# A change to a kernel

A Trainium2 kernel in raw Bass. Each change is traced through the code before it is run; then its result is given, and at the end why.

## The inputs

From the reference program:

~~~python
kernel_name = 'mk_sandwich_d1_jaxref_r4_c83c6a'
~~~

The reference program's inputs, by name, type and shape:

~~~text
L0_attn_x: float32 [1, 4096, 512]
L0_attn_A_log: float32 [512, 16]
L0_attn_D_skip: float32 [512]
L0_attn_W_x: float32 [512, 96]
L0_attn_W_dt: float32 [64, 512]
L0_attn_b_dt: float32 [512]
L0_ffn_gate_w: float32 [512, 8]
L0_ffn_w1: float32 [8, 512, 2048]
L0_ffn_b1: float32 [8, 2048]
L0_ffn_w2: float32 [8, 2048, 512]
L0_ffn_b2: float32 [8, 512]
L0_ffn_wd: float32 [8, 512, 32]
L0_ffn_wu: float32 [8, 32, 512]
L0_ffn_sw1: float32 [512, 2048]
L0_ffn_sb1: float32 [2048]
L0_ffn_sw2: float32 [2048, 512]
L0_ffn_sb2: float32 [512]
L0_ffn_swd: float32 [512, 32]
L0_ffn_swu: float32 [32, 512]
~~~

## The kernel

This version passes the check below. Parts that the changes do not touch are left out, as marked.

~~~python
from contextlib import ExitStack
import concourse.bass as bass
from concourse import mybir
F32 = mybir.dt.float32
F32R = mybir.dt.float32r
I32 = mybir.dt.int32
ALU = mybir.AluOpType
ACT = mybir.ActivationFunctionType
AXX = mybir.AxisListType.X
P = 128
T, D = 4096, 512
NS, RANK = 16, 64
DT = D // P
CH = 512
CT = CH // P
NCH = T // CH
NT = T // P
E, K = 8, 2
CAP = int(T * 1.25 / E)
SLOTS = K * CAP
FF, LR = 4 * D, 32
FC = FF // P
# ... lines 23 to 27 left out
def pass_gate(eng, sem, value, gate):
    after(eng, sem, value)
    eng.sem_inc(gate, 1)
def in_pairs(eng, body, first, last, peel=1):
# ... lines 32 to 34 left out
    with eng.Fori(first + peel, last) as i:
# ... lines 36 to 41 left out
def staged(eng, *stages):
# ... lines 43 to 48 left out
    for c in range(NCH, NCH + max(lag for lag, _ in stages)):
# ... lines 50 to 52 left out
def prepare(nc, sem, const, x, A_log, D_skip, W_x, W_dt, b_dt, dt_d, dtx_d, bc_d, skip_d):
    ident, A_neg, eps = const["ident"], const["A_neg"], const["eps"]
    NX = RANK + 2 * NS
    with ExitStack() as ctx:
        def sb(name, shape, dt=F32):
            return ctx.enter_context(nc.sbuf_tensor(name, shape, dt))
        def two(name, shape):
            return [sb(f"{name}{q}", shape) for q in range(2)]
        wx = sb("wx", [P, DT, NX])
        wdt = sb("wdt", [RANK, D])
        bdt = sb("bdt", [P, DT])
        alog = sb("alog", [P, DT, NS])
        dbc = sb("dbc", [P, D])
        xin, xn, xnT = two("xin", [P, CT, D]), two("xn", [P, CT, D]), two("xnT", [P, DT, CH])
        st, mv = two("st", [P, CT, 6]), two("mv", [P, CT, 2])
        sd, rstd, nmr = two("sd", [P, CT]), two("rstd", [P, CT]), two("nmr", [P, CT])
        xpT = two("xpT", [NX, CH])
        au = two("au", [P, DT, CH])
        w1 = two("w1", [P, DT, CH])
        lg = two("lg", [P, DT, CH])
        rz = two("rz", [P, DT, CH])
        dx = two("dx", [P, DT, CH])
        sk = two("sk", [P, CT, D])
        psT = [ctx.enter_context(nc.psum_tensor(f"a_psT{q}", [P, CH], F32)) for q in range(2)]
        psX = ctx.enter_context(nc.psum_tensor("a_psX", [P, CH], F32))
        psZ = ctx.enter_context(nc.psum_tensor("a_psZ", [P, DT, CH], F32))
# ... lines 79 to 87 left out
        g_sp, g_pool, g_dve = (sem(f"a_gate_{n}") for n in ("sp", "pool", "dve"))
# ... lines 89 to 92 left out
        def _(sp):
            def load(i, q):
                c = i * 2 + q
                pass_gate(sp, s_xn, (c - 1) * CT, g_sp)
                sp.dma_start(xin[q][:, :, :], x[bass.ds(c * CH, CH), :].rearrange("(t p) d -> p t d", p=P))\
                    .then_inc(s_xin[q], 16)
            def store(i, q):
                c = i * 2 + q
                cols = bass.ds(c * CH, CH)
                pass_gate(sp, s_xpT, c + 1, g_sp)
                sp.dma_start(bc_d[:, cols], xpT[q][RANK:NX, :]).then_inc(s_out[q], 16)
                pass_gate(sp, s_sk, (c + 1) * CT, g_sp)
                sp.dma_start(skip_d[bass.ds(c * CH, CH), :].rearrange("(t p) d -> p t d", p=P), sk[q][:, :, :])\
                    .then_inc(s_out[q], 16)
                pass_gate(sp, s_dt, c + 1, g_sp)
                sp.dma_start(dt_d[:, :, cols].rearrange("a p t -> p a t"), lg[q][:, :, :]).then_inc(s_out[q], 16)
                pass_gate(sp, s_dx, c + 1, g_sp)
# ... lines 110 to 116 left out
        def _(pool):
            nc.gpsimd.memset(ident[:, :], 0.0).then_inc(s_ident0, 1)
            nc.gpsimd.memset(eps[:, :], EPS).then_inc(s_eps, 1)
            pool.wait_ge(s_ident0, 1)
            nc.gpsimd.affine_select(out=ident[:, :], in_=ident[:, :], compare_op=ALU.not_equal, fill=1.0,
# ... lines 122 to 129 left out
            def rest(i, q):
                c = i * 2 + q
                pool.wait_ge(s_d, c + 1)
                nc.gpsimd.tensor_tensor(au[q][:, :, :], au[q][:, :, :], w1[q][:, :, :], ALU.subtract).then_inc(s_n, 1)
# ... lines 134 to 138 left out
        def _(act):
# ... lines 140 to 159 left out
            def project(i, q):
# ... lines 161 to 164 left out
                nc.scalar.copy(xpT[q][:, :], psX[0:NX, :]).then_inc(s_xpT, 1)
# ... lines 166 to 180 left out
        def _(dve):
# ... lines 182 to 184 left out
            def stats(i, q):
# ... lines 186 to 190 left out
                for t in range(CT):
                    pass_gate(dve, s_st, c * CT + t + 1, g_dve)
# ... lines 193 to 233 left out
        def _(pe):
            pe.wait_ge(s_ident, 1)
            pe.wait_ge(s_w, 64)
            def body(i, q):
                c = i * 2 + q
                pe.wait_ge(s_xn, (c + 1) * CT)
                for d in range(DT):
                    after(pe, s_xnT, c * DT + d - 1)
                    for t in range(CT):
                        last = nc.tensor.transpose(psT[d % 2][:, t * P:(t + 1) * P],
                                                   xn[q][:, t, d * P:(d + 1) * P], ident[:, :])
                    last.then_inc(s_xT, 1)
                after(pe, s_xpT, c)
                for d in range(DT):
                    pe.wait_ge(s_xnT, c * DT + d + 1)
                    last = nc.tensor.matmul(psX[0:NX, :], wx[:, d, :], xnT[q][:, d, :],
                                            start=(d == 0), stop=(d == DT - 1))
                last.then_inc(s_xp, 1)
                pe.wait_ge(s_xpT, c + 1)
                after(pe, s_rz, c * DT)
                for d in range(DT):
                    last = nc.tensor.matmul(psZ[:, d, :], wdt[:, d * P:(d + 1) * P], xpT[q][0:RANK, :],
                                            start=True, stop=True)
                last.then_inc(s_z, 1)
            staged(pe, (1, body))
def scan(nc, sem, const, x, dt_d, dtx_d, bc_d, skip_d, x1_d):
    ident, A_neg, eps, mv1 = const["ident"], const["A_neg"], const["eps"], const["mv_x1"]
    NU = NS * DT
    NU_, NH_, NP_ = 3, 6, 6
    with ExitStack() as ctx:
        def sb(name, shape, dt=F32):
            return ctx.enter_context(nc.sbuf_tensor(name, shape, dt))
        def two(name, shape):
            return [sb(f"{name}{q}", shape) for q in range(2)]
        dts, dtx = two("dts", [P, DT, CH]), two("dtxs", [P, DT, CH])
        Bs = two("Bs", [NS, CH])
        Cb = two("Cb", [P, NS, CH])
        skp, xr = two("skp", [P, CT, D]), two("xr", [P, CT, D])
# ... lines 272 to 276 left out
        ys = sb("ys", [P, CT, D])
        yo = two("yo", [P, CT, D])
# ... lines 279 to 283 left out
        psY = [ctx.enter_context(nc.psum_tensor(f"b_psY{t}", [P, D], F32)) for t in range(CT)]
# ... lines 285 to 295 left out
        def _(sp):
            def load(i, q):
                c = i * 2 + q
                cols = bass.ds(c * CH, CH)
                pass_gate(sp, s_p, (c - 1) * NU, g_sp)
# ... lines 301 to 304 left out
                if not (isinstance(i, int) and i == 0):
                    store(i - 1, q)
                    pass_gate(sp, s_out[q], i * 16, g_sp)
                rows = bass.ds(c * CH, CH)
                sp.dma_start(skp[q][:, :, :], skip_d[rows, :].rearrange("(t p) d -> p t d", p=P))\
                    .then_inc(s_pl[q], 16)
                sp.dma_start(xr[q][:, :, :], x[rows, :].rearrange("(t p) d -> p t d", p=P)).then_inc(s_pl[q], 16)
            def store(i, q):
                c = i * 2 + q
                pass_gate(sp, s_x1, (c + 1) * CT, g_sp)
# ... lines 315 to 322 left out
        def _(act):
# ... lines 324 to 328 left out
            def keep(c, k):
                act.wait_ge(s_h, c * NU + k + 1)
                nc.scalar.copy(carry[:, k:k + 1], h[(k % NH_)][:, CH - 1:CH]).then_inc(s_ca, 1)
# ... lines 332 to 358 left out
        def _(dve):
# ... lines 360 to 377 left out
            def take(c, q):
# ... lines 379 to 381 left out
                for t in range(CT):
                    nc.vector.tensor_tensor(ys[:, t, :], psY[t][:, :], skp[q][:, t, :], ALU.add).then_inc(s_ys, 1)
# ... lines 384 to 387 left out
            def aggregate(c):
                after(dve, s_sd, c)
                pass_gate(dve, s_st, (c + 1) * CT, g_dve)
# ... lines 391 to 407 left out
            def aggregate_x1(c):
                pass_gate(dve, s_st2, (c + 1) * CT, g_dve)
# ... lines 410 to 445 left out
        def _(pool):
            nc.gpsimd.memset(sel[:, :, :], 0.0).then_inc(s_sel0, 1)
            pool.wait_ge(s_sel0, 1)
            nc.gpsimd.affine_select(out=sel[:, :, :], in_=sel[:, :, :], compare_op=ALU.not_equal, fill=1.0,
                                    base=0, pattern=[[-1, NS], [0, P]], channel_multiplier=1).then_inc(s_sel, 1)
            def body(i, q):
                c = i * 2 + q
                pool.wait_ge(s_ld[q], (i + 1) * 64)
                for k in range(NU):
                    g = c * NU + k
                    pool.wait_ge(s_h, g + 1)
                    if k >= NP_:
                        pool.wait_ge(s_y, g - NP_ + 1)
                    else:
                        after(pool, s_y, c * NU)
                    nc.gpsimd.tensor_tensor(pr[k % NP_][:, :], h[k % NH_][:, :], Cb[q][:, k // DT, :], ALU.mult)\
                        .then_inc(s_p, 1)
            in_pairs(pool, body, 0, NCH // 2)
        @block.tensor
        def _(pe):
            pe.wait_ge(s_sel, 1)
            def spread(c, q, n):
                if n >= 2:
                    pe.wait_ge(s_u, c * NU + (n - 1) * DT)
                else:
                    after(pe, s_u, c * NU)
                nc.tensor.matmul(psB[n % 2][:, :], sel[:, n, :], Bs[q][:, :], start=True, stop=True).then_inc(s_bb, 1)
            def body(i, q):
                c = i * 2 + q
                pe.wait_ge(s_ld[q], (i + 1) * 64)
                spread(c, q, 0)
                spread(c, q, 1)
                for k in range(NU):
                    n, d = k // DT, k % DT
                    if k == 0:
                        after(pe, s_ys, c * CT)
                    pe.wait_ge(s_p, c * NU + k + 1)
                    for t in range(CT):
                        last = nc.tensor.matmul(psY[t][:, d * P:(d + 1) * P], pr[k % NP_][:, t * P:(t + 1) * P],
                                                ident[:, :], start=(k == 0), stop=(k == NU - 1),
                                                skip_group_check=True)
                    last.then_inc(s_y, 1)
                    if d == DT - 1 and n + 2 < NS:
                        spread(c, q, n + 2)
            in_pairs(pe, body, 0, NCH // 2)
J = FC + 1
BT = 4
SB = T // (BT * P)
# ... lines 494 to 499 stand in the diff
PICKED = 4 + 6 * K
LEAD, TRAIL = 3, 2
def experts(nc, sem, const, w, x1_d, xt_d, sh_d, y_d):
    ident, eps, mv1 = const["ident"], const["eps"], const["mv_x1"]
    wgt, row_g = const["wgt"], const["row_g"]
    with ExitStack() as ctx:
        def sb(name, shape, dt=F32, where=ctx):
            return where.enter_context(nc.sbuf_tensor(name, shape, dt))
# ... lines 508 to 514 stand in the diff
        hl = [sb(f"hl{q}", [P, 512], F32R) for q in range(2)]
        raw = [sb(f"raw{q}", [P, 512]) for q in range(RING)]
        xrow = [sb(f"xrow{q}", [P, D]) for q in range(2)]
        yst = [sb(f"yst{q}", [P, D]) for q in range(2)]
        b2bc = sb("b2bc", [P, D])
        lg = sb("lg", [P, NT, E])
        b1T = sb("b1T", [P, (E + 1) * FC])
        b1e = sb("b1e", [P, FC])
        graw = sb("graw", [P, DT, E])
        rs1, nm1 = sb("rs1", [P, NT]), sb("nm1", [P, NT])
        slot_tok = sb("slot_tok", [P, E * ST])
        idx = sb("idx", [P, ST], I32)
        rt = ExitStack()
        OH = sb("OH", [P, K, NT, E], F32, rt)
        RA = sb("RA", [P, K, NT, E], F32, rt)
        RB = sb("RB", [P, K, NT, E], F32, rt)
        U, ones = sb("U", [P, P], F32, rt), sb("ones", [P, P], F32, rt)
        m8, r8, w8 = sb("m8", [P, NT], F32, rt), sb("r8", [P, NT], F32, rt), sb("w8", [P, E], F32, rt)
        mx, pos = sb("mx", [P, K, NT], F32, rt), sb("pos", [P, K, NT], F32, rt)
        tok, tok_f = sb("tok", [P, NT], I32, rt), sb("tok_f", [P, NT], F32, rt)
        count_i = RA[:, :, :, :].rearrange("p k t e -> p (k t e)").bitcast(I32)[:, 0:P]
        count_f = U
        late = RB[:, 1, :, :].rearrange("p t e -> p (t e)").bitcast(I32)
        row_i = late[:, 0:K * NT].rearrange("p (k t) -> p k t", k=K)
        hl_i = late[:, K * NT:3 * K * NT].rearrange("p (h k t) -> p h k t", h=2, k=K)
        hl_f = RA[:, :, :, :].rearrange("p k t e -> p (k t e)")[:, 0:2 * K * NT]\
            .rearrange("p (h k t) -> p h k t", h=2, k=K)
        rt.close()
        X.append((sb("Xch", [P, DT, 256], F32R), sb("Xcl", [P, DT, 256], F32R)))
        low1 = [xrow[0][:, k * P:(k + 1) * P] for k in range(HOT)]
        high1 = [xrow[1][:, k * P:k * P + E * ST] for k in range(HOT)]
        psH = [ctx.enter_context(nc.psum_tensor(f"c_psH{q}", [P, 512], F32)) for q in range(2)]
        psT = [ctx.enter_context(nc.psum_tensor(f"c_psT{q}", [P, DT, P], F32)) for q in range(2)]
        psY = [ctx.enter_context(nc.psum_tensor(f"c_psY{t}", [P, D], F32)) for t in range(BT)]
        s_raw = [sem(f"c_raw{q}") for q in range(RING)]
        s_xrow = [sem(f"c_xrow{q}") for q in range(2)]
        s_xg = [sem(f"c_gathered{q}") for q in range(2)]
        s_xts = [sem(f"c_xt_stored{q}") for q in range(2)]
        s_yst = [sem(f"c_y_stored{q}") for q in range(2)]
        s_whi, s_wlo, s_pad, s_gin, s_ghi, s_glo = (
            sem(f"c_{n}") for n in ("weights_hi", "weights_lo", "pad", "gate_in", "gate_hi", "gate_lo"))
        s_bin, s_bt, s_b1, s_b2, s_sd, s_rs, s_nm = (
            sem(f"c_{n}") for n in ("b1_in", "b1_turned", "b1", "b2", "std", "rstd", "nmr"))
        s_norm, s_T, s_xhi, s_xlo = (sem(f"c_{n}") for n in ("normed", "turned", "x_hi", "x_lo"))
        s_mm1, s_gelu, s_hhi, s_hlo, s_mm2, s_yev = (
            sem(f"c_{n}") for n in ("hidden", "gelu", "h_hi", "h_lo", "mm2", "y_out"))
        s_lT, s_lP, s_lg = (sem(f"c_{n}") for n in ("logits_T", "logits_turned", "logits"))
        s_rc, s_v, s_ex, s_cum, s_rows, s_low, s_high, s_add, s_idx = (
            sem(f"c_{n}") for n in ("router_consts", "router_step", "router_exp", "cumulated",
                                    "rows", "low_one_hot", "high_one_hot", "slots_added", "expert_slots"))
        s_cf, s_st = sem("c_counts"), sem("c_slot_tokens")
        s_b1e = sem("c_b1_expert")
        g_sp, g_pool, g_pe, g_act, g_dve = (sem(f"c_gate_{n}") for n in ("sp", "pool", "pe", "act", "dve"))
        block = ctx.enter_context(nc.Block("experts"))
        def shared(b):
            return dict(B=b, t0=b * BT, th=b * (BT // 2), n=BT, gathered=False)
        def expert(e, k):
            o, n = EB[k]
            return dict(B=e * 3 + SB + k, t0=e * ST + NT + o, th=e * (ST // 2) + (NT + o) // 2, n=n,
                        gathered=True)
        X_OF = (2, 0, 1)
        def piece(wset, w_):
            W1, W2, WD, WU = wset
            r = raw[w_ % RING]
# ... lines 579 to 594 stand in the diff
            def at(a):
                return a[bass.ds(e, 1), :, :].rearrange("o r c -> (o r) c")
            return at(w["w1"]), at(w["w2"]), at(w["wd"]), at(w["wu"])
        SHARED_W = (w["sw1"], w["sw2"], w["swd"], w["swu"])
        y_v = y_d.rearrange("(e j p) d -> e p j d", e=E, j=ST)
        @block.sync
        def _(sp):
# ... lines 602 to 608 stand in the diff
                    load_chunk(s, wset, j)
            def row_in(b, t):
                at, q = shared(b), t % 2
                pass_gate(sp, s_T, at["t0"] + t - 1, g_sp)
                pass_gate(sp, s_xts[q], (at["th"] + t // 2) * 16, g_sp)
                sp.dma_start(xrow[q][:, :], x1_d[bass.ds(b * (BT * P) + t * P, P), :]).then_inc(s_xrow[q], 16)
            def row_out(b, t):
                q = t % 2
                pass_gate(sp, s_norm, b * BT + t + 1, g_sp)
                sp.dma_start(xt_d[bass.ds(b * (BT * P) + t * P, P), :], xrow[q][:, :]).then_inc(s_xts[q], 16)
            def rows(b):
                for t in range(BT):
                    row_in(b, t)
                    row_out(b, t)
            def store(at, dest):
                for t in range(at["n"]):
                    pass_gate(sp, s_yev, at["t0"] + t + 1, g_sp)
                    sp.dma_start(dest(t), yst[t % 2][:, :]).then_inc(s_yst[t % 2], 16)
            def store_shared(b):
                store(shared(b), lambda t: sh_d[bass.ds(b * (BT * P) + t * P, P), :])
            def store_expert(e, k):
                store(expert(e, k), lambda t: y_v[bass.ds(e, 1), :, EB[k][0] + t, :].rearrange("o p d -> (o p) d"))
            def bias2(e, at):
                pass_gate(sp, s_yev, at["t0"], g_sp)
                sp.dma_start(b2bc[:, :], w["b2"][bass.ds(e, 1), :].rearrange("o d -> (o d)").partition_broadcast(P))\
                    .then_inc(s_b2, 16)
            sp.dma_start(raw[0][:, 0:P], w["b1"].rearrange("e (c p) -> (e c) p", p=P)).then_inc(s_bin, 16)
            sp.dma_start(raw[1][0:FC, 0:P], w["sb1"].rearrange("(c p) -> c p", p=P)).then_inc(s_bin, 16)
            sp.dma_start(b2bc[:, :], w["sb2"].partition_broadcast(P)).then_inc(s_b2, 16)
            sp.dma_start(graw[:, :, :], w["gate"].rearrange("(a p) e -> p a e", p=P)).then_inc(s_gin, 16)
            rows(0)
            sp.wait_ge(s_bt, 2)
            for j in range(J):
                load_chunk(0, SHARED_W, j)
                if j - 2 in FRONT:
                    row_in(1, FRONT.index(j - 2))
                if j - 4 in FRONT:
                    row_out(1, FRONT.index(j - 4))
            row_out(1, BT - 1)
            with sp.Fori(1, SB - 1) as b:
                store_shared(b - 1)
                rows(b + 1)
            store_shared(SB - 2)
            load_pieces(1, weights_of(0))
            store_shared(SB - 1)
            bias2(0, expert(0, 0))
            store_expert(0, 0)
            store_expert(0, 1)
            def steady(e):
                load_pieces(e + 1, weights_of(e))
                store_expert(e - 1, 2)
                bias2(e, expert(e, 0))
                store_expert(e, 0)
                store_expert(e, 1)
            with sp.Fori(1, E) as e:
                steady(e)
            store_expert(E - 1, 2)
            for q in range(2):
                sp.wait_ge(s_yst[q], (NT + E * ST) // 2 * 16)
                sp.wait_ge(s_xts[q], NT // 2 * 16)
# ... lines 669 to 676 stand in the diff
            def convert_chunk(s, j, old=None):
                for w_ in pieces_of(j):
                    convert(s, w_, None if old is None else old["B"] * J + j + 1)
            def normalise(b, t):
                at = shared(b)
                pass_gate(act, s_xrow[t % 2], (at["th"] + t // 2 + 1) * 16, g_act)
                col = b * BT + t
                nc.scalar.activation(xrow[t % 2][:, :], xrow[t % 2][:, :], ACT.Identity,
                                     bias=nm1[:, bass.ds(col, 1)], scale=rs1[:, bass.ds(col, 1)]).then_inc(s_norm, 1)
            def x_hi(at, xb, used, t):
                act.wait_ge(s_T, at["t0"] + t + 1)
                if used is not None:
                    after(act, s_mm1, used)
                nc.scalar.copy(X[xb][0][:, :, t * P:(t + 1) * P], psT[t % 2][:, :, :]).then_inc(s_xhi, 1)
            def run(at, b1, logits=False, nxt=None, wset=None, lead=False, extra=None):
                G, n = at["B"] * J, at["n"]
                for j in range(J):
                    if lead and j + LEAD < J:
                        convert_chunk(0, j + LEAD)
                    if nxt and nxt[3] and j + 1 in FRONT:
                        nxt[3](FRONT.index(j + 1))
# ... lines 698 to 706 stand in the diff
                        nc.scalar.activation(h32[:, 0:n * P], psH[j % 2][:, 0:n * P], ACT.Gelu,
                                             bias=b1[:, j - 1:j]).then_inc(s_gelu, 1)
                    if nxt and j - 1 in FRONT and FRONT.index(j - 1) < nxt[0]["n"]:
                        x_hi(*nxt[:3], FRONT.index(j - 1))
                    if extra and j in extra:
                        extra[j]()
                    if wset is not None and j >= TRAIL:
                        convert_chunk(wset, j - TRAIL, at)
                if wset is not None:
                    for j in range(J - TRAIL, J):
                        convert_chunk(wset, j, at)
# ... lines 718 to 724 stand in the diff
                x_hi(shared(0), 0, None, t)
            act.wait_ge(s_bt, 1)
            nc.scalar.copy(b1T[:, 0:E * FC], psH[0][:, 0:E * FC]).then_inc(s_b1, 1)
            act.wait_ge(s_bt, 2)
            nc.scalar.copy(b1T[:, E * FC:], psH[1][:, 0:FC]).then_inc(s_b1, 1)
            act.wait_ge(s_b1, 2)
            for j in range(LEAD):
                convert_chunk(0, j)
            def shared_block(b, q, **more):
                run(shared(b), b1T[:, E * FC:], logits=True,
                    nxt=(shared(b + 1), 1 - q, b * J, lambda t: normalise(b + 1, t)), **more)
            shared_block(0, 0, lead=True)
            with act.Fori(0, SB // 2 - 1) as i:
                shared_block(i * 2 + 1, 1)
                shared_block(i * 2 + 2, 0)
            def exponentials():
                act.wait_ge(s_v, 2)
                nc.scalar.activation(lg[:, :, :], lg[:, :, :], ACT.Exp).then_inc(s_ex, 1)
            run(shared(SB - 1), b1T[:, E * FC:], logits=True, wset=1, extra={2: exponentials})
            for t in range(EB[0][1]):
                x_hi(expert(0, 0), X_OF[0], None, t)
            def expert_blocks(e, last=False):
                def nxt(e_, k):
                    return (expert(e_, k), X_OF[k], (expert(e_, k)["B"] - 2) * J, None)
                pass_gate(act, s_gelu, expert(e, 0)["B"] * J, g_act)
                nc.scalar.copy(b1e[:, :], b1T[:, bass.ds(e * FC, FC)]).then_inc(s_b1e, 1)
                act.wait_ge(s_b1e, e + 1)
                run(expert(e, 0), b1e, nxt=nxt(e, 1))
                run(expert(e, 1), b1e, nxt=nxt(e, 2))
                if last:
                    run(expert(e, 2), b1e)
                else:
                    run(expert(e, 2), b1e, nxt=nxt(e + 1, 0), wset=e + 2)
            with act.Fori(0, E - 1) as e:
                expert_blocks(e)
            expert_blocks(E - 1, last=True)
        @block.gpsimd
# ... lines 762 to 768 stand in the diff
                at = expert(e, k)
                pass_gate(pool, s_T, at["t0"] + t - 1, g_pool)
                nc.gpsimd.indirect_dma_start(
                    out=xrow[t % 2][:, :], out_offset=None, in_=xt_d[:, :],
                    in_offset=bass.IndirectOffsetOnAxis(ap=idx[:, EB[k][0] + t:EB[k][0] + t + 1], axis=0),
                    bounds_check=T - 1).then_inc(s_xg[t % 2], 16)
            def slots(e):
                pass_gate(pool, s_idx, e + 1, g_pool)
            nc.gpsimd.memzero(L1h[:, :, :]).then_inc(s_pad, 1)
            nc.gpsimd.memzero(L1l[:, :, :]).then_inc(s_pad, 1)
            nc.gpsimd.memset(U[:, :], 1.0).then_inc(s_rc, 1)
            nc.gpsimd.memset(ones[:, :], 1.0).then_inc(s_rc, 1)
            nc.gpsimd.iota(tok[:, :], [[P, NT]], base=0, channel_multiplier=1).then_inc(s_rc, 1)
            nc.gpsimd.iota(count_i, [[1, P]], base=0, channel_multiplier=0).then_inc(s_rc, 1)
            for e in range(E):
                nc.gpsimd.memset(w8[:, e:e + 1], float(E - e)).then_inc(s_rc, 1)
            pool.wait_ge(s_rc, 4 + E)
# ... lines 786 to 792 stand in the diff
            for j in range(J):
                lows(1, j)
            for q in range(2):
                pool.wait_ge(s_xts[q], NT // 2 * 16)
            slots(0)
            for t in range(EB[0][1]):
                gather(0, 0, t)
            def steady(e, last=False):
                for k in (1, 2):
                    for t in range(EB[k][1]):
                        gather(e, k, t)
                if last:
                    return
                slots(e + 1)
                for t in range(EB[0][1]):
                    gather(e + 1, 0, t)
                for j in range(J):
                    lows(e + 2, j)
            with pool.Fori(0, E - 1) as e:
                steady(e)
            steady(E - 1, last=True)
        @block.vector
        def _(dve):
            def x_lo(at, xb, t):
                dve.wait_ge(s_xhi, at["t0"] + t + 1)
                cols = slice(t * P, (t + 1) * P)
                nc.vector.tensor_tensor(X[xb][1][:, :, cols], psT[t % 2][:, :, :], X[xb][0][:, :, cols].bitcast(F32),
                                        ALU.subtract).then_inc(s_xlo, 1)
# ... lines 821 to 834 stand in the diff
                                              psH[0][:, 0:BT * E].rearrange("p (t e) -> p t e", e=E)).then_inc(s_lg, 1)
                    if nxt and j - 1 in FRONT and FRONT.index(j - 1) < nxt[0]["n"]:
                        x_lo(*nxt, FRONT.index(j - 1))
                    if extra and j in extra:
                        for part in extra[j]:
                            part()
                dve.wait_ge(s_mm2, G + J)
                dve.wait_ge(s_b2, bias_count)
                for t in range(n):
                    after(dve, s_yst[t % 2], (at["th"] + t // 2) * 16)
                    nc.vector.tensor_tensor(yst[t % 2][:, :], psY[t][:, :], b2bc[:, :], ALU.add).then_inc(s_yev, 1)
            count = [0]
            def step(ins):
                count[0] += 1
                ins.then_inc(s_v, 1)
                dve.wait_ge(s_v, count[0])
            def over_e(a):
                return a.unsqueeze(2).to_broadcast([P, NT, E])
            v = nc.vector
            w8b = w8[:, :].unsqueeze(1).to_broadcast([P, NT, E])
            def less_max():
                dve.wait_ge(s_lg, SB)
                dve.wait_ge(s_rc, 5 + E)
                v.tensor_copy(tok_f[:, :], tok[:, :]).then_inc(s_cf, 1)
                step(v.tensor_reduce(m8[:, :], lg[:, :, :], AXX, ALU.max))
                step(v.tensor_tensor(lg[:, :, :], lg[:, :, :], over_e(m8[:, :]), ALU.subtract))
            def probabilities():
                dve.wait_ge(s_ex, 1)
                step(v.tensor_reduce(m8[:, :], lg[:, :, :], AXX, ALU.add))
                step(v.reciprocal(r8[:, :], m8[:, :]))
                step(v.tensor_tensor(lg[:, :, :], lg[:, :, :], over_e(r8[:, :]), ALU.mult))
            def pick(k):
                step(v.tensor_reduce(wgt[:, k, :], lg[:, :, :], AXX, ALU.max))
                step(v.tensor_tensor(RB[:, k, :, :], lg[:, :, :], over_e(wgt[:, k, :]), ALU.is_equal))
                step(v.tensor_tensor(RB[:, k, :, :], RB[:, k, :, :], w8b, ALU.mult))
                step(v.tensor_reduce(mx[:, k, :], RB[:, k, :, :], AXX, ALU.max))
                step(v.tensor_tensor(OH[:, k, :, :], RB[:, k, :, :], over_e(mx[:, k, :]), ALU.is_equal))
                if k + 1 < K:
                    step(v.scalar_tensor_tensor(lg[:, :, :], OH[:, k, :, :], -2.0, lg[:, :, :], ALU.mult, ALU.add))
                else:
                    assert count[0] == PICKED
            def totals():
                dve.wait_ge(s_cum, 1)
                v.tensor_copy(count_f[:, :], count_i).then_inc(s_cf, 1)
                dve.wait_ge(s_cf, 2)
                step(v.tensor_copy(RB[:, :, :, :].rearrange("p k t e -> p (k t e)"),
# ... lines 881 to 884 left out
            def places():
                step(v.tensor_tensor(RA[:, :, :, :], RA[:, :, :, :], RB[:, :, :, :], ALU.subtract))
# ... lines 887 to 910 left out
            def expert_slots(e):
                pass_gate(dve, s_T, expert(e, 0)["t0"], g_dve)
# ... lines 913 to 945 left out
            def expert_blocks(e, last=False):
                run(expert(e, 0), (e + 2) * 16, nxt=(expert(e, 1), X_OF[1]))
                run(expert(e, 1), (e + 2) * 16, nxt=(expert(e, 2), X_OF[2]))
                if not last:
                    expert_slots(e + 1)
                run(expert(e, 2), (e + 2) * 16, nxt=None if last else (expert(e + 1, 0), X_OF[0]))
            with dve.Fori(0, E - 1) as e:
                expert_blocks(e)
            expert_blocks(E - 1, last=True)
        @block.tensor
        def _(pe):
            def turn(at, t):
                if at["gathered"]:
                    pe.wait_ge(s_xg[t % 2], (at["th"] - NT // 2 + t // 2 + 1) * 16)
                else:
                    pe.wait_ge(s_norm, at["t0"] + t + 1)
                after(pe, s_xlo, at["t0"] + t - 1)
                for d in range(DT):
                    last = nc.tensor.transpose(psT[t % 2][:, d, :], xrow[t % 2][:, d * P:(d + 1) * P], ident[:, :])
                last.then_inc(s_T, 1)
            def products(out, pairs):
                n = 3 * len(pairs)
                i = 0
                for (ah, al), (bh, bl) in pairs:
                    for a, b in ((ah, bh), (ah, bl), (al, bh)):
                        last = nc.tensor.matmul(out, a, b, start=(i == 0), stop=(i == n - 1))
                        i += 1
                return last
            def run(at, xb, s, logits=False, nxt=None, extra=None):
                G, n = at["B"] * J, at["n"]
                Xh, Xl = X[xb]
                cols = slice(0, n * P)
                def up(j):
                    pe.wait_ge(s_wlo, s * PIECES + (4 if j == 0 else 4 + 2 * j))
                    after(pe, s_gelu, G + j - 1 if j >= 2 else G)
                    if j == 0:
                        pe.wait_ge(s_xlo, at["t0"] + n)
                        wh, wl = L1h, L1l
                        if logits:
                            pe.wait_ge(s_glo, 1)
                    else:
                        wh, wl = W1h[:, j - 1, :, :], W1l[:, j - 1, :, :]
                    if logits and j == 2:
                        pe.wait_ge(s_lg, at["B"] + 1)
                    products(psH[j % 2][:, cols], [((wh[:, d, :], wl[:, d, :]), (Xh[:, d, cols], Xl[:, d, cols]))
                                                   for d in range(DT)]).then_inc(s_mm1, 1)
                def down(j):
# ... lines 993 to 1005 stand in the diff
                    if j + 1 < J:
                        up(j + 1)
                    if logits and j == 0:
# ... lines 1009 to 1015 stand in the diff
                        turn(nxt, t)
                    if extra and j in extra:
                        extra[j]()
                    down(j)
            for t in range(BT):
                turn(shared(0), t)
            pe.wait_ge(s_bin, 32)
            nc.tensor.transpose(psH[0][:, 0:P], raw[0][:, 0:P], ident[:, :]).then_inc(s_bt, 1)
            nc.tensor.transpose(psH[1][:, 0:FC], raw[1][0:FC, 0:P], ident[0:FC, 0:FC]).then_inc(s_bt, 1)
            pe.wait_ge(s_b1, 2)
            def shared_block(b, q):
                run(shared(b), q, 0, logits=True, nxt=shared(b + 1))
            shared_block(0, 0)
            with pe.Fori(0, SB // 2 - 1) as i:
                shared_block(i * 2 + 1, 1)
                shared_block(i * 2 + 2, 0)
            def cumulate():
                pe.wait_ge(s_v, PICKED)
                pe.wait_ge(s_rc, 5 + E)
                flat = OH[:, :, :, :].rearrange("p k t e -> p (k t e)")
                nc.tensor.matmul(psT[0][:, :, :].rearrange("p a b -> p (a b)"), U[:, :], flat, start=True, stop=True)
                nc.tensor.matmul(psT[1][:, :, :].rearrange("p a b -> p (a b)"), ones[:, :], flat,
                                 start=True, stop=True).then_inc(s_cum, 1)
            run(shared(SB - 1), 1, 0, logits=True, extra={8: cumulate})
            for g in range(K * NT):
                pe.wait_ge(s_low, g + 1)
                pe.wait_ge(s_high, g + 1)
                nc.tensor.matmul(psT[0][:, 0, 0:E * ST], low1[g % HOT], high1[g % HOT],
                                 start=(g == 0), stop=(g == K * NT - 1)).then_inc(s_add, 1)
            for t in range(EB[0][1]):
                turn(expert(0, 0), t)
            def expert_blocks(e, last=False):
                run(expert(e, 0), X_OF[0], e + 1, nxt=expert(e, 1))
                run(expert(e, 1), X_OF[1], e + 1, nxt=expert(e, 2))
                run(expert(e, 2), X_OF[2], e + 1, nxt=None if last else expert(e + 1, 0))
            with pe.Fori(0, E - 1) as e:
                expert_blocks(e)
            expert_blocks(E - 1, last=True)
def combine(nc, sem, const, x1_d, sh_d, y_d, out):
    wgt, row_g, eps = const["wgt"], const["row_g"], const["eps"]
    N, G = 6, 2
    NG = NT // G
    with ExitStack() as ctx:
        def ring(name, *shape):
            return [ctx.enter_context(nc.sbuf_tensor(f"d_{name}{q}", [P, G, *shape], F32)) for q in range(N)]
        y0, y1, shr, x1r = ring("y0", D), ring("y1", D), ring("sh", D), ring("x1", D)
# ... lines 1062 to 1068 left out
        def _(sp):
            def rows(a, g):
                return a[g * G * P:(g + 1) * G * P, :].rearrange("(t p) d -> p t d", p=P)
            def store(g):
                sp.wait_ge(s_x, (g + 1) * G)
                sp.dma_start(rows(out, g), y0[g % N][:, :, :]).then_inc(s_o[g % N], 16)
            for g in range(NG):
                q = g % N
                after(sp, s_x, (g - N + 1) * G)
                sp.dma_start(shr[q][:, :, :], rows(sh_d, g)).then_inc(s_l[q], 16)
                sp.dma_start(x1r[q][:, :, :], rows(x1_d, g)).then_inc(s_l[q], 16)
# ... lines 1080 to 1086 left out
        def _(pool):
            for g in range(NG):
                q = g % N
                after(pool, s_o[q], g // N * 16)
                for k, (dst, s_g) in enumerate(((y0, s_g0), (y1, s_g1))):
                    for t in range(G):
                        nc.gpsimd.indirect_dma_start(
                            out=dst[q][:, t, :], out_offset=None, in_=y_d[:, :],
                            in_offset=bass.IndirectOffsetOnAxis(ap=row_g[:, k, g * G + t:g * G + t + 1], axis=0),
                            bounds_check=E * SLOTS - 1).then_inc(s_g[q], 16)
        @block.scalar
        def _(act):
            def weigh(g):
                q = g % N
                act.wait_ge(s_g0[q], (g // N + 1) * G * 16)
                for t in range(G):
                    nc.scalar.mul(y0[q][:, t, :], y0[q][:, t, :], wgt[:, 0, g * G + t:g * G + t + 1]).then_inc(s_a, 1)
            def norm(g):
                q = g % N
                act.wait_ge(s_mv, (g + 1) * G)
                nc.scalar.activation(sd[q][:, :], mv[q][:, :, 1], ACT.Sqrt, bias=eps[:, :]).then_inc(s_sd, 1)
                act.wait_ge(s_nm, g + 1)
                for t in range(G):
# ... lines 1110 to 1117 left out
        def _(dve):
            v = nc.vector
            def add(g):
                q = g % N
                dve.wait_ge(s_g1[q], (g // N + 1) * G * 16)
                for t in range(G):
                    dve.wait_ge(s_a, g * G + t + 1)
                    v.scalar_tensor_tensor(y0[q][:, t, :], y1[q][:, t, :], wgt[:, 1, g * G + t:g * G + t + 1],
                                           y0[q][:, t, :], ALU.mult, ALU.add).then_inc(s_b, 1)
                dve.wait_ge(s_l[q], (g // N + 1) * 32)
                for t in range(G):
                    dve.wait_ge(s_b, g * G + t + 1)
                    v.scalar_tensor_tensor(y0[q][:, t, :], shr[q][:, t, :], 0.2, y0[q][:, t, :], ALU.mult, ALU.add)\
                        .then_inc(s_c, 1)
                for t in range(G):
                    dve.wait_ge(s_c, g * G + t + 1)
                    v.bn_stats(st[q][:, t, :], y0[q][:, t, :]).then_inc(s_st, 1)
                for t in range(G):
                    dve.wait_ge(s_st, g * G + t + 1)
# ... lines 1137 to 1144 left out
            def residual(g):
                q = g % N
                for t in range(G):
                    dve.wait_ge(s_n, g * G + t + 1)
# ... lines 1149 to 1162 left out
def program(nc, a, out):
    with ExitStack() as ctx:
        def sem(name):
            return ctx.enter_context(nc.semaphore(name))
# ... lines 1167 to 1169 left out
        bc_d, skip_d = dram("bc_d", (2 * NS, T)), dram("skip_d", (T, D))
        x1_d, xt_d, sh_d = dram("x1_d", (T, D)), dram("xt_d", (T, D)), dram("sh_d", (T, D))
        y_d = dram("y_d", (E * SLOTS, D))
        const = {n: ctx.enter_context(nc.sbuf_tensor(n, s, d)) for n, s, d in (
            ("ident", [P, P], F32), ("eps", [P, 1], F32), ("mv_x1", [P, NT, 2], F32),
            ("wgt", [P, K, NT], F32), ("row_g", [P, K, NT], I32))}
        with nc.sbuf_tensor("A_neg", [P, DT, NS], F32) as const["A_neg"]:
# ... lines 1177 to 1181 left out
def kernel(**inputs):
# ... lines 1183 to 1187 left out
    arrays["x"] = arrays["x"].reshape(T, D)
    arrays = {f"in_{short}": v for short, v in arrays.items()}
    aps = {n[3:]: nc.dram_tensor(n, v.shape, F32, kind="ExternalInput").ap() for n, v in arrays.items()}
    out = nc.dram_tensor("out", (T, D), F32, kind="ExternalOutput").ap()
    program(nc, aps, out)
    r = run_bass_kernel_spmd(nc, [arrays], core_ids=[0])
    return r.results[0]["out"].reshape(1, T, D)
~~~

## The check

Each version is built for the chip and then run in the instruction-level simulator with its race detector on. The run must end, and the outputs must be finite and agree with the reference within bounds. A version can fail by a data race, a semaphore race, a deadlock, NaN or inf, wrong values, a read of memory that it has not written, or a refusal by the build. The simulator fills memory that was never written with NaN and refuses most reads of bytes that still belong to an earlier tile. The race detector takes semaphore waits and drains, with what follows from them, as order. Queue order serves between TensorE's matmuls and transposes, except in the row-tile case below; on another engine it does not order a compute instruction's write after an earlier compute instruction's read, whatever the distance. It also counts as data races, when nothing orders them, two engines on one PSUM bank and 32-partition quadrant, reads included; two matmuls from different row tiles of one tiling mode into one bank and quadrant; and two Pool instructions in which different Q7 cores both read or both write the same 16 partitions, the cores being counted from each operand's start partition. A wait on an engine's compute instruction covers its earlier compute instructions. Most reads of SBUF or PSUM bytes last written under another tensor's name are refused, padding included.

## Change 1, to the kernel above

~~~diff
--- before.py
+++ after.py
@@ -494,6 +494,7 @@
 ST = SLOTS // P
 EB = ((0, 2), (2, 4), (6, 4))
 PIECES = 4 + 2 * FC
+L3 = 3 * LR
 RING = 4
 FRONT = (2, 6, 10, 14)
 HOT = 4
@@ -508,7 +509,7 @@
         W1h, W1l = sb("W1h", [P, FC, DT, P], F32R), sb("W1l", [P, FC, DT, P], F32R)
         W2h, W2l = sb("W2h", [P, FC, D], F32R), sb("W2l", [P, FC, D], F32R)
         L1h, L1l = sb("L1h", [P, DT, P], F32R), sb("L1l", [P, DT, P], F32R)
-        L2h, L2l = sb("L2h", [LR, D], F32R), sb("L2l", [LR, D], F32R)
+        L2 = sb("L2", [L3, D], F32R)
         X = [(sb(f"X{n}h", [P, DT, r], F32R), sb(f"X{n}l", [P, DT, r], F32R)) for n, r in (("a", 512), ("b", 512))]
         h32 = sb("h32", [P, 512])
         hh = [sb(f"hh{q}", [P, 512], F32R) for q in range(2)]
@@ -579,16 +580,18 @@
             if w_ < 2:
                 a = slice(2 * w_, 2 * w_ + 2)
                 v = r[:, 0:2 * LR].rearrange("p (a n) -> p a n", a=2)
-                return WD.rearrange("(a p) n -> p a n", p=P)[:, a, :], v, L1h[:, a, 0:LR], L1l[:, a, 0:LR]
+                hi, lo = (m[:, a, 0:L3].rearrange("p a (g n) -> p a g n", g=3) for m in (L1h, L1l))
+                return (WD.rearrange("(a p) n -> p a n", p=P)[:, a, :], v, hi, lo,
+                        v.unsqueeze(2).to_broadcast([P, 2, 3, LR]))
             if w_ < 4:
                 a = slice((w_ - 2) * 256, (w_ - 1) * 256)
-                return WU[:, a], r[0:LR, 0:256], L2h[:, a], L2l[:, a]
+                return WU[:, a], r[0:L3, 0:256], L2[:, a], L2[LR:2 * LR, a], r[0:L3, 0:256]
             j = (w_ - 4) // 2
             if w_ % 2 == 0:
                 v = r[:, :].rearrange("p (a n) -> p a n", a=DT)
                 return (W1.rearrange("(a p) f -> p a f", p=P)[:, :, j * P:(j + 1) * P], v,
-                        W1h[:, j, :, :], W1l[:, j, :, :])
-            return W2[j * P:(j + 1) * P, :], r[:, :], W2h[:, j, :], W2l[:, j, :]
+                        W1h[:, j, :, :], W1l[:, j, :, :], v)
+            return W2[j * P:(j + 1) * P, :], r[:, :], W2h[:, j, :], W2l[:, j, :], r[:, :]
         def pieces_of(j):
             return range(0, 4) if j == 0 else range(2 + 2 * j, 4 + 2 * j)
         def weights_of(e):
@@ -602,7 +605,11 @@
             def load_chunk(s, wset, j):
                 for w_ in pieces_of(j):
                     pass_gate(sp, s_wlo, s * PIECES + w_ - RING + 1, g_sp)
-                    src, view, _, _ = piece(wset, w_)
+                    src, view = piece(wset, w_)[:2]
+                    if w_ in (2, 3):
+                        for g in range(2):
+                            sp.dma_start(view[g * LR:(g + 1) * LR, :], src).then_inc(s_raw[w_ % RING], 16)
+                        view = view[2 * LR:L3, :]
                     sp.dma_start(view, src).then_inc(s_raw[w_ % RING], 16)
             def load_pieces(s, wset):
                 for j in range(J):
@@ -669,8 +676,8 @@
         @block.scalar
         def _(act):
             def convert(s, w_, used=None):
-                _, view, hi, _ = piece(SHARED_W, w_)
-                act.wait_ge(s_raw[w_ % RING], (s * (PIECES // RING) + w_ // RING + 1) * 16)
+                _, _, hi, _, view = piece(SHARED_W, w_)
+                act.wait_ge(s_raw[w_ % RING], (s * (PIECES // RING) + w_ // RING + 1 + (2 * s + 2) * (w_ % RING > 1)) * 16)
                 if used is not None:
                     act.wait_ge(s_mm2, used)
                 nc.scalar.copy(hi, view).then_inc(s_whi, 1)
@@ -698,9 +705,9 @@
                     act.wait_ge(s_mm1, G + j + 1)
                     after(act, s_hlo, G + j)
                     if j == 0:
-                        nc.scalar.activation(h32[0:LR, 0:n * P], psH[0][0:LR, 0:n * P], ACT.Gelu).then_inc(s_gelu, 1)
+                        nc.scalar.activation(h32[0:L3, 0:n * P], psH[0][0:L3, 0:n * P], ACT.Gelu).then_inc(s_gelu, 1)
                         if logits:
-                            nc.scalar.copy(h32[LR:LR + E, :], psH[0][LR:LR + E, :]).then_inc(s_lT, 1)
+                            nc.scalar.copy(h32[L3:L3 + E, :], psH[0][L3:L3 + E, :]).then_inc(s_lT, 1)
                     else:
                         if logits and j == 1:
                             act.wait_ge(s_lP, at["B"] + 1)
@@ -718,7 +725,7 @@
             nc.scalar.activation(rs1[:, :], mv1[:, :, 1], ACT.Sqrt, bias=eps[:, :]).then_inc(s_sd, 1)
             act.wait_ge(s_pad, 2)
             act.wait_ge(s_gin, 16)
-            nc.scalar.copy(L1h[:, :, LR:LR + E], graw[:, :, :]).then_inc(s_ghi, 1)
+            nc.scalar.copy(L1h[:, :, L3:L3 + E], graw[:, :, :]).then_inc(s_ghi, 1)
             act.wait_ge(s_nm, 1)
             for t in range(BT):
                 normalise(0, t)
@@ -762,7 +769,11 @@
         def _(pool):
             def lows(s, j):
                 for w_ in pieces_of(j):
-                    _, view, hi, lo = piece(SHARED_W, w_)
+                    _, _, hi, lo, view = piece(SHARED_W, w_)
+                    if w_ in (2, 3):
+                        hi, view = lo, view[LR:2 * LR, :]
+                    if w_ in (2, 4):
+                        pass_gate(pool, s_wlo, s * PIECES + w_, g_pool)
                     pool.wait_ge(s_whi, s * PIECES + w_ + 1)
                     nc.gpsimd.tensor_tensor(lo, view, hi.bitcast(F32), ALU.subtract).then_inc(s_wlo, 1)
             def gather(e, k, t):
@@ -786,7 +797,7 @@
             nc.gpsimd.affine_select(out=U[:, :], in_=U[:, :], compare_op=ALU.is_gt, fill=0.0,
                                     base=0, pattern=[[1, P]], channel_multiplier=-1).then_inc(s_rc, 1)
             pool.wait_ge(s_ghi, 1)
-            nc.gpsimd.tensor_tensor(L1l[:, :, LR:LR + E], graw[:, :, :], L1h[:, :, LR:LR + E].bitcast(F32),
+            nc.gpsimd.tensor_tensor(L1l[:, :, L3:L3 + E], graw[:, :, :], L1h[:, :, L3:L3 + E].bitcast(F32),
                                     ALU.subtract).then_inc(s_glo, 1)
             for j in range(J):
                 lows(0, j)
@@ -821,14 +832,21 @@
             def run(at, bias_count, logits=False, nxt=None, extra=None):
                 G, n = at["B"] * J, at["n"]
                 for j in range(J):
-                    rows = LR if j == 0 else P
-                    a = (slice(0, rows), slice(0, n * P))
+                    a = (slice(0, P), slice(0, n * P))
                     after(dve, s_mm2, G + j - 1 if j >= 2 else G)
                     dve.wait_ge(s_gelu, G + j + 1)
-                    nc.vector.tensor_copy(hh[j % 2][a], h32[a]).then_inc(s_hhi, 1)
-                    dve.wait_ge(s_hhi, G + j + 1)
-                    nc.vector.tensor_tensor(hl[j % 2][a], h32[a], hh[j % 2][a].bitcast(F32), ALU.subtract)\
-                        .then_inc(s_hlo, 1)
+                    if j == 0:
+                        two, third = ((slice(*r), a[1]) for r in ((0, 2 * LR), (2 * LR, L3)))
+                        nc.vector.tensor_copy(hh[0][two], h32[two])
+                        nc.vector.tensor_copy(hl[0][third], h32[third]).then_inc(s_hhi, 1)
+                        dve.wait_ge(s_hhi, G + 1)
+                        nc.vector.tensor_tensor(hh[0][third], h32[third], hl[0][third].bitcast(F32), ALU.subtract)\
+                            .then_inc(s_hlo, 1)
+                    else:
+                        nc.vector.tensor_copy(hh[j % 2][a], h32[a]).then_inc(s_hhi, 1)
+                        dve.wait_ge(s_hhi, G + j + 1)
+                        nc.vector.tensor_tensor(hl[j % 2][a], h32[a], hh[j % 2][a].bitcast(F32), ALU.subtract)\
+                            .then_inc(s_hlo, 1)
                     if logits and j == 0:
                         dve.wait_ge(s_lP, at["B"] + 1)
                         nc.vector.tensor_copy(lg[:, bass.ds(at["B"] * BT, BT), :],
@@ -993,13 +1011,15 @@
                     if j == 0:
                         after(pe, s_yev, at["t0"])
                     pe.wait_ge(s_hlo, G + j + 1)
-                    rows = LR if j == 0 else P
-                    wh, wl = (L2h, L2l) if j == 0 else (W2h[:, j - 1, :], W2l[:, j - 1, :])
                     for t in range(n):
                         c = slice(t * P, (t + 1) * P)
+                        if j == 0:
+                            last = nc.tensor.matmul(psY[t][:, :], hh[0][0:L3, c], L2[:, :], start=True, stop=False)
+                            continue
+                        wh, wl = W2h[:, j - 1, :], W2l[:, j - 1, :]
                         for i, (a, b) in enumerate(((hh, wh), (hh, wl), (hl, wh))):
-                            last = nc.tensor.matmul(psY[t][:, :], a[j % 2][0:rows, c], b[0:rows, :],
-                                                    start=(j == 0 and i == 0), stop=(j == J - 1 and i == 2))
+                            last = nc.tensor.matmul(psY[t][:, :], a[j % 2][:, c], b,
+                                                    start=False, stop=(j == J - 1 and i == 2))
                     last.then_inc(s_mm2, 1)
                 up(0)
                 for j in range(J):
@@ -1009,7 +1029,7 @@
                         pass_gate(pe, s_lT, at["B"] + 1, g_pe)
                         for t in range(BT):
                             last = nc.tensor.transpose(psH[0][:, t * E:(t + 1) * E],
-                                                       h32[LR:LR + E, t * P:(t + 1) * P], ident[LR:LR + E, LR:LR + E])
+                                                       h32[L3:L3 + E, t * P:(t + 1) * P], ident[L3:L3 + E, L3:L3 + E])
                         last.then_inc(s_lP, 1)
                     if nxt and j in FRONT and FRONT.index(j) < nxt["n"]:
                         t = FRONT.index(j)
~~~

### Trace

1. Hunks in order.
 - Constants: `L3 = 3 * LR` = 96.
 - Buffers: `L2h`, `L2l` ([32, 512] each) become one `L2` [96, 512] in F32R.
 - `piece`: returns five items. Down weights go three times into `L1h/L1l` columns 0:96. Pieces 2 and 3 target `L2[:, a]`, with lows in `L2[32:64, a]`.
 - `load_chunk`: three DMAs for pieces 2 and 3, on `s_raw[2]` and `s_raw[3]`.
 - `convert`: new `s_raw` count.
 - ACT: Gelu on rows 0:96, logits on rows 96:104; the gate weights move to columns 96:104.
 - Pool `lows`: in-place form for pieces 2 and 3, gates at pieces 2 and 4; gate lows move to 96:104.
 - DVE: the j = 0 split writes `hh[0]` and uses `hl[0][64:96]`.
 - PE: `down(0)` is one K = 96 product per t; the logits transpose reads partitions 96:104.

2. Shapes in `piece`. `L1h[:, a, 0:L3]` is [128, 2, 96], rearranged to [128, 2, 3, 32]. `v` is [128, 2, 32]; `unsqueeze(2).to_broadcast([P, 2, 3, LR])` matches. That is three free dimensions; the Trainium skill's scalar-operands page gives the vector two-tensor layout as three 3-D patterns, partitions being counted apart, and output dimensions g and n merge anyway. `DT` = 4, so pieces 0 and 1 fill a = 0:2 and 2:4. Columns 104:128 keep the zeros of `memzero`, and 96:104 hold the gate. Column groups do not overlap.

3. Does the `s_raw` count fit three DMAs? `PIECES` = 36, so each slot takes nine pieces a set. Slots 2 and 3 now receive 11 DMAs a set.
 - s = 0, w_ = 2: (0 + 0 + 1 + 2)·16 = 48, exactly three DMAs.
 - w_ = 6: (0 + 1 + 1 + 2)·16 = 64.
 - w_ = 34: (8 + 1 + 2)·16 = 176 = 11·16.
 - s = 1, w_ = 2: (9 + 1 + 4)·16 = 224 = 14·16.
 - s = 8, w_ = 35: (72 + 8 + 1 + 18)·16 = 99·16, the final total.
 - Slots 0 and 1 multiply the extra by false and keep nine a set.
 Each wait equals everything issued on that slot so far. Could piece 6 contribute early and fill the count for piece 2? Its load needs `s_wlo` ≥ 3, which needs the Pool's piece 2 after `s_whi`, which needs ACT to have passed 48. No mixed count can meet the wait.

4. Raw slot reuse. For s = 1, w_ = 2, the three DMAs wait for `s_wlo` ≥ 36 + 2 − 3 = 35, the completion of piece 34, the former holder of raw[2]. ACT had read it before the Pool did. The three targets 0:32, 32:64 and 64:96 are disjoint, so no order among them is needed, and ACT reads only these 96 rows.

5. Order on `L2`. ACT writes `L2[:, a]` rows 0:96, then increments `s_whi`. Pool waits for `s_whi` ≥ s·36 + 3 at piece 2, then writes `L2[32:64, a]` = raw − hi from its own location. Elementwise in place is safe because output and input coincide exactly. The result is [hi; lo; hi]. PE's `up(0)` waits for `s_wlo` ≥ s·36 + 4, so both column halves are finished before `down(0)`. For the next set, ACT waits for `s_mm2` ≥ B·17 + 1 before pieces 0 to 3, that is, `down(0)` of the set's last block, the last reader. Chunk 0 is thus covered for `L2` and `L1`.

6. Q7 cores. Operands starting at partition 32 with 32 rows are counted on cores 0 and 1, whereas full operands put partitions 32:64 on cores 2 and 3. Does piece 2 overlap piece 1? `pass_gate(pool, s_wlo, s * PIECES + w_, g_pool)` at w_ = 2 waits for s·36 + 2, the completion of pieces 0 and 1 and all earlier Pool work. Pieces 2 and 3 use the same cores. At w_ = 4 the wait is s·36 + 4, after piece 3. Nothing else comes between 3 and 4, since chunk 0 holds 0 to 3 and chunk 1 begins with 4. These waits are on already issued work, so they cannot deadlock.

7. DVE at j = 0. The first copy writes `hh[0][0:64]` with no increment; the second writes `hl[0][64:96]` and raises `s_hhi`. The wait for G + 1 covers both. The subtraction writes `hh[0][64:96]` and raises `s_hlo`. `s_hhi` and `s_hlo` still rise once per j, so later counts G + j + 1 hold. Inputs `h32[64:96]` and `hl[0][64:96]` start in one quadrant, so the cross-quadrant hang does not arise. Starts at 64 with 32 rows are ordinary quadrant starts.

8. Reuse of those buffers. The last j of a block is 16, even, so it used `hh[0]` and `hl[0]`; DVE at j = 0 waits for `s_mm2` ≥ G, all earlier `down` calls. At j = 2, `hl[0]` is overwritten after DVE's own read at j = 0; `s_mm2` ≥ G + 1 follows PE's wait for `s_hlo` ≥ G + 1, so the write follows that read. ACT overwrites `h32` at j = 1 only after `s_hlo` ≥ G + 1, which covers both DVE copies too.

9. Values. Row groups give hh·hi + hh·lo + hl·hi, the same three products summed over K = 96. `start=True` occurs once per psY bank and `stop` at j = 16, i = 2. Hidden rows 0:96 are three equal copies because the columns of `L1h` and `L1l` are. All F32R operands come from instructions writing F32R tensors.

10. Logits. ACT copies `psH[0][96:104]` to `h32[96:104]`, raising `s_lT`; PE transposes with `ident[96:104, 96:104]`, an 8×8 identity. Is a start at 96 legal for PE? The Trainium skill's tensor-engine page lists row positions 0, 32, 64 and 96. K = 8 fits the tile at 96. The four transposes share one row tile, and `up(0)` into psH[0] uses full height and completed before ACT's read. ACT at j = 1 waits for `s_lP` before overwriting `h32`, and DVE reads psH[0] after `s_lP`.

11. K = 96 in `down(0)` starts at row 0 and spans three quadrants, so it is in the full-height mode like the K = 128 products after it into the same psY bank. No different row tile of one mode meets there.

12. Space falls by 2 KiB per partition. The five-item `piece` is unpacked consistently in `load_chunk`, `convert` and `lows`. The factor `2 * s` with a loop value is ordinary expression arithmetic; its lowering is not shown, and nothing printed refuses it.

13. No fault was found. The riskiest new access is Pool's start-32 `L2` lows beside full-height instructions, closed by the `pass_gate` at w_ in (2, 4); the next is the PE read at partition 96, closed by the allowed row positions. The forecast is a pass, with a small remaining chance of a build refusal.

Verdict before the run: it passes the check (chance of passing: 84 in 100).

### Result

The version failed with a data race.

~~~text
RaceCondition: Serialization hazard (Pool instruction with Q7 core 2 reading SBUF partitions 32-47 then Pool instruction with Q7 core 0 reading SBUF partitions 32-47): the earlier instruction completes at semaphore $171 >= 96 and engine Pool has only waited for $171 >= 80 when the current instruction issues; two Q7 cores both reading, or both writing, the same 16 SBUF partitions at the same time can corrupt data and hang the Pool engine (seen on trn2 hardware). Make the Pool engine wait for the earlier instruction's completion before it issues the current one.
Earlier instruction:
I-10490 :  PL DMACopy out=[dt.float32@xrow0_set:[[512, 128], [1, 512]]] in=[dt.float32@xt_d_set:[[512, 4096], [1, 512]], dt.int32@idx_set:[[10, 128], [1, 1]], R[Pool_val_4095_10488]] queue=qPoolDynamic mode=Copy oob_is_err=True cce_op=AluOpType.bypass single_packet=False ant_dge_precooked=False  update:S[c_gathered0]+=16
Current instruction:
I-10513 :  PL TensorTensor wait:S[c_weights_hi]>=R[Pool_tmp_10510] out=[dt.float32r@L2_set+16384:[[512, 32], [1, 256]]] in=[dt.float32@raw2_set+16384:[[512, 32], [1, 256]], dt.float32@L2_set+16384:[[512, 32], [1, 256]]] op=AluOpType.subtract  update:S[c_weights_lo]++1
~~~

## Trying a fix

The earlier instruction is a gather on `c_gathered0`, whose cores read `idx` from partition 0, so core 2 reads 32-47. The current one is piece 2 of `lows`: `L2` at offset 16384 = 32·512, partition 32, so core 0 reads 32-47. The change set this off with `hi, view = lo, view[LR:2 * LR, :]`. On `s_xg[0]`, expert 0 gives 1 + 2 + 2 gathers, 80; `gather(1, 0, 0)` brings 96, and `lows(2, 0)` follows it. Step 6 took the `s_wlo` gate for all Pool work, but a gather signals only `s_xg`. The Pool needs the completion of both gathers, the one on `s_xg[1]` too. A wait before `lows(e + 2, j)` supplies it once per expert; `lows(0, j)` and `lows(1, j)` precede every gather.

~~~diff
--- before.py
+++ after.py
@@ -818,4 +818,6 @@
                 for t in range(EB[0][1]):
                     gather(e + 1, 0, t)
+                for q in range(2):
+                    pass_gate(pool, s_xg[q], ((e + 1) * (ST // 2) + 1) * 16, g_pool)
                 for j in range(J):
                     lows(e + 2, j)
~~~

With `ST` = 10, each semaphore must reach (5(e + 1) + 1)·16: 96 at e = 0, every gather issued so far on that slot. Both DMAs are already issued, so the wait cannot deadlock, and the next gather on either slot is issued after it, so no later increment can fill the count. Pieces 2 and 3 remain separated from piece 4 by its gate. The remaining risk is a later fault, such as wrong values, that this race hid. Chance of passing: 88 in 100.

The patched version passed the check.

The run confirms that waiting on both `s_xg` semaphores closes the race, and the check found no second fault behind it; the patched version was not run on a chip. The body of `after`, through which `pass_gate` waits, is among the lines left out; that it waits for the given count is borne out by the pass alone. This cures the fault and keeps the K = 96 product whole. It gives up the overlap of the two gathers with pieces 0 and 1, which start at partition 0 and need no such wait. The printed code shows no further place to mend.

## Why change 1 failed

Two Pool instructions whose operands start at different partitions can put different Q7 cores on the same 16 partitions. Where both read them or both write them, the check's description counts a data race, and the message asks that the Pool wait for the earlier instruction's completion before it issues the later one. For a gather in `experts` that completion is signalled on `s_xg`.

Before the change the Pool lows started at partition 0, as the gathers do, so each core stayed on its own partitions. The `s_whi` wait does not help: with `TRAIL` = 2, ACT converts chunk 0 at j = 2, while the `x_hi` that depends on the gather comes at j = 3.

The two-core hazard is real on trn2; corruption in this instance was not observed.

The trace in hindsight. Step 6 went wrong. It found the right hazard, then closed it with "the completion of pieces 0 and 1 and all earlier Pool work", and it looked only at the neighbours inside `lows`.

The printed `steady` places `gather(e + 1, 0, t)` immediately before the loop over `lows(e + 2, j)`, and each gather ends in `.then_inc(s_xg[t % 2], 16)`. In the failing version no Pool line waits on `s_xg`; that wait stands in PE's `turn`. Following it through `x_hi` and `convert_chunk(wset, j - TRAIL, at)` would have shown no path back to the Pool in time.

Step 13 repeats the false closure. Step 2 also applied a Vector-engine layout to a Pool operand, which proves nothing for the Pool, although the build raised no objection. The recounts of `s_raw` in step 3 hold.

To carry over. When a Pool compute operand moves to another start partition, list every Pool instruction that may be in flight with it, indirect DMAs included. Where different Q7 cores would then both read or both write the same 16 partitions, check that the Pool has waited for the earlier instruction to complete, directly or through a chain of waits, or has passed an explicit drain after it. A wait on later Pool arithmetic covers earlier Pool arithmetic, but it does not cover an earlier gather.
